# A change to a kernel

A Trainium2 kernel in raw Bass. Each change is traced through the code before it is run; then its result is given, and at the end why.

## The inputs

From the reference program:

~~~python
kernel_name = 'mk_flamingo_gated_d2_seqx_r8_0cca89'
~~~

The reference program's inputs, by name, type and shape:

~~~text
x: float32 [2, 512, 128]
ctx_1024: float32 [2, 32, 128]
mask_Bx1xSxS2_bk1: bool [2, 1, 512, 32]
g_xattn: float32 [2]
g_ffn: float32 [2]
L0_xattn_Wq: float32 [128, 128]
L0_xattn_bq: float32 [128]
L0_xattn_Wk: float32 [128, 128]
L0_xattn_bk: float32 [128]
L0_xattn_Wv: float32 [128, 128]
L0_xattn_bv: float32 [128]
L0_xattn_Wo: float32 [128, 128]
L0_xattn_bo: float32 [128]
L0_ffn_gamma1: float32 [128]
L0_ffn_Wq: float32 [128, 128]
L0_ffn_bq: float32 [128]
L0_ffn_Wdown: float32 [128, 64]
L0_ffn_bdown: float32 [64]
L0_ffn_Wup: float32 [64, 256]
L0_ffn_bup: float32 [256]
L0_ffn_Wo: float32 [128, 128]
L0_ffn_bo: float32 [128]
L0_ffn_gamma2: float32 [128]
L0_ffn_Wg: float32 [128, 8]
L0_ffn_bg: float32 [8]
L0_ffn_We: float32 [8, 128, 128]
L1_xattn_Wq: float32 [128, 128]
L1_xattn_bq: float32 [128]
L1_xattn_Wk: float32 [128, 128]
L1_xattn_bk: float32 [128]
L1_xattn_Wv: float32 [128, 128]
L1_xattn_bv: float32 [128]
L1_xattn_Wo: float32 [128, 128]
L1_xattn_bo: float32 [128]
L1_ffn_Wr: float32 [128, 64]
L1_ffn_br: float32 [64]
L1_ffn_Wup: float32 [64, 128, 32]
L1_ffn_bup: float32 [64, 32]
L1_ffn_Wgate: float32 [64, 128, 32]
L1_ffn_bgate: float32 [64, 32]
L1_ffn_Wdown: float32 [64, 32, 128]
L1_ffn_bdown: float32 [64, 128]
~~~

## The kernel

This version passes the check below. Parts that the changes do not touch are left out, as marked.

~~~python
from contextlib import ExitStack
import concourse.bass as bass
from concourse import mybir
ALU = mybir.AluOpType
ACT = mybir.ActivationFunctionType
AX = mybir.AxisListType
F32 = mybir.dt.float32
F32R = mybir.dt.float32r
U8 = mybir.dt.uint8
def at_least(eng, sem, value):
    if value > 0:
        eng.wait_ge(sem, value)
# ... lines 13 to 21 left out
def gated_layers(nc, a, out):
# ... lines 23 to 26 left out
    T = B * S
    P = 128
    NT = T // P
    TB = S // P
    L = a["L0_ffn_Wdown"].shape[1]
    E0 = a["L0_ffn_We"].shape[0]
    E1, _, EH = a["L1_ffn_Wup"].shape
    G = 64
    NG = T // G
    BUDGET = NG * 16
    NC = E1 * EH // P
    EC = P // EH
# ... lines 39 to 41 left out
    SC = float(HD) ** -0.5
    HALF = T // 2
    GH = HALF // G
    assert P == D and B == 2 and HALF == S == 512 and 2 * E1 == P and H * C == 512
    with ExitStack() as ctx:
# ... lines 47 to 52 left out
        def before(name, shape, dt=F32):
# ... lines 54 to 60 left out
        brow = sb("brow", [P, 8 * D + E0 + E1])
# ... lines 62 to 70 left out
        we = sb("we", [P, E0, D])
        wr = sb("wr", [P, E1])
        w_up_gate = sb("w_up_gate", [P, 2, E1, EH])
        wup, wgate = w_up_gate[:, 0], w_up_gate[:, 1]
        wdn = sb("wdn", [P, NC, D])
        bdn = sb("bdn", [P, 2, D])
        bug_in = sb("bug_in", [2 * NC, P])
        bug = sb("bug", [P, 2, NC])
# ... lines 79 to 88 left out
        less = sb("less", [P, HALF])
# ... lines 90 to 93 left out
        sel = sb("sel", [P, NC, P], F32R)
        halfcol = sb("halfcol", [P, 2])
        products = before("products", [P, 2, 2, H * H * HD])
        hg_high = sb("hg_high", [P, NC // 2, T])
        assert 2 * 2 * H * H * HD == NC // 2 * T
        hg_low = sb("hg_low", [P, NC // 2, T])
        early = hg_low[:, :, :].rearrange("p c t -> p (c t)")
        def hidden_values(c, b):
            return (hg_low, hg_high)[c // (NC // 2)][:, c % (NC // 2), b * HALF:(b + 1) * HALF]
        taken = [0]
        def shared(*dims):
# ... lines 105 to 109 left out
            assert taken[0] <= NC // 2 * T
# ... lines 111 to 114 left out
        wT = [sb(f"wT{l}", [P, 4, D]) for l in (0, 1)]
# ... lines 116 to 133 left out
        yT = sb("yT", [P, 3, 2, P])
# ... lines 135 to 142 left out
        oT = sb("oT", [P, 3, 2, D])
# ... lines 144 to 146 left out
        eB = sb("eB", [P, 2, H * H])
        xp = sb("xp", [P, 2, D])
        sq = sb("sq", [P, D])
        ssq = sb("ssq", [P, NT])
        lns = sb("lns", [P, NT])
        rms = sb("rms", [P, NT])
        h2 = sb("h2", [P, 2, D])
        h2T = sb("h2T", [P, P])
        gmx = sb("gmx", [P, NT])
        gex = sb("gex", [P, 2, E0])
        gsum = sb("gsum", [P, NT])
        grec = sb("grec", [P, NT])
        rmx = sb("rmx", [P, NT])
        rex = sb("rex", [P, 2, E1])
        rsum = sb("rsum", [P, NT])
        rrec = sb("rrec", [P, NT])
        rsc = sb("rsc", [P, TB, 2, E1])
        rT = sb("rT", [P, HALF])
        sorts = sb("sorts", [P, 2, HALF])
        sort = [sorts[:, i, :] for i in (0, 1)]
        gs = sb("gs", [P, GH])
        gmin = sb("gmin", [P, GH])
        allgs = sb("allgs", [P, 2 * HALF])
        small = sb("small", [P, 16, GH])
        tied = sb("tied", [P, 2, GH], mybir.dt.bfloat16)
        st2 = sb("st2", [P, 8])
        gt = sb("gt", [P, HALF])
        other = gt
        cum = sb("cum", [P, HALF])
        eq = sb("eq", [P, HALF])
        fs = sb("fs", [P, HALF])
        silu = sb("silu", [P, 4, HALF])
        e = (e0, silu[:, 0:2, :])
# ... lines 180 to 185 stand in the diff
        fsr = sb("fsr", [P, 2, HALF], F32R)
        hgate = allgs[:, :].rearrange("p (e d) -> p e d", e=E0)
        hgateT = gsb[:, 0:2, :].rearrange("p a t -> p (a t)")
        rden = sb("rden", [P, 2, TB])
        scale3 = sb("scale3", [P, 2, TB])
        fT = sb("fT", [P, T])
        diag = fT[:, :].rearrange("p (c q) -> p c q", c=GH)
        res = allgs[:, :].rearrange("p (t d) -> p t d", t=NT)
        pTA, pTB, pS0, pS1, pE0, pE1, pO, pW = [bank(n) for n in ("pTA", "pTB", "pS0", "pS1", "pE0", "pE1", "pO", "pW")]
        pS, pE = (pS0, pS1), (pE0, pE1)
        BC = (pS0, pS1, pTA, pTB)
        score_ps = pE1[:, 0:H * H]
        oraw = pE1[:, 2 * P:3 * P]
        xp_ps = pE1[:, 3 * P:4 * P]
        ld_x = [sem("ld_x0"), sem("ld_x1")]
        ld_ctx = sem("ld_ctx")
        ld_w = [[sem(f"ld_w{l}k"), sem(f"ld_w{l}qvo")] for l in (0, 1)]
        ld_gate = sem("ld_gate")
        ld_b = [sem("ld_b0"), sem("ld_b1")]
        ld_rows = [sem(f"ld_rows{k}") for k in range(3)]
        ld_mask = sem("ld_mask")
        ld_ffn0 = sem("ld_ffn0")
        ld_ffn1 = sem("ld_ffn1")
        ld_up = sem("ld_up")
        ld_bug = sem("ld_bug")
        stored = sem("stored")
        rows_zero = sem("rows_zero")
        eps_set = sem("eps_set")
        bdn_zero = sem("bdn_zero")
        consts = sem("consts")
        sel_done = sem("sel_done")
        pool_steps = sem("pool_steps")
        vec_steps = sem("vec_steps")
# ... lines 219 to 259 left out
        late_up_ps = sem("late_up_ps")
        late_gate_ps = sem("late_gate_ps")
        late_silu_done = sem("late_silu_done")
        late_gate_done = sem("late_gate_done")
# ... lines 264 to 275 left out
        allgs_done = sem("allgs_done")
# ... lines 277 to 313 left out
                CS7 CP4 CV6 DL3 CP5 DN4 CV7 CP6 DN5 DL4 CP7 DN6 DL5 DW3 DN7 DW4 DL6 DW5 DL7 DW6 DW7
            """,
            "gpsimd": """
                KB0 SC0 BN0 BN1 BQ0 BN2 BQ1 BA0 BA1 BN3 BQ2 BN4 BQ3 BA2 BN5 BA3 BQ4 CN0 BQ5 BA4 BN6 CN1 BA5 BQ6 BN7 CN2 BQ7
                BA6 CN3 BA7 CN4 CN5 CN6 CN7
            """,
        }
        ORDER = {engine: [word.partition("+") for word in words.split()] for engine, words in ORDER.items()}
        SPARE = {(word[:2], int(word[2:])): int(n) for word, _, n in ORDER["tensor"] if n}
        ORDER = {engine: [(word[:2], int(word[2:])) for word, _, _ in words] for engine, words in ORDER.items()}
        IN_BANK = {"TA": "AY AQ BY CY CQ DY", "TB": "SU AO BO BT CO", "S": "AS BK CS DL",
                   "E": "AT BX BZ CT", "O": "AV BM CV", "W": "SV AP BP BL CP"}
        place, use, uses = {}, {}, {}
        for group, steps_in in IN_BANK.items():
            names = ("S0", "S1") if group == "S" else (group,)
            for k, step in enumerate(s for s in ORDER["tensor"] if s[0] in steps_in.split()):
                place[step], use[step] = names[k % len(names)], k // len(names)
                uses[place[step]] = use[step] + 1
        filled = {name: sem(f"filled_{name}") for name in uses}
        emptied = {name: sem(f"emptied_{name}") for name in uses}
        score_bank = {"S0": pS0, "S1": pS1}
        bank_of = dict(score_bank, TA=pTA, TB=pTB, E=pE0, O=pO, W=pW)
        spare_values = ones[:, 0:256].bitcast(mybir.dt.bfloat16)
        def bank_free(pe, step, t):
            at_least(pe, emptied[place[step, t]], use[step, t])
        def in_bank(eng, step, t):
            if t >= 0:
                eng.wait_ge(filled[place[step, t]], use[step, t] + 1)
        def read_out(eng, step, t):
            eng.wait_ge(emptied[place[step, t]], use[step, t] + 1)
        LAST = 4
        def down_bank(b, j):
            if b == 0 or j < 2:
# ... lines 347 to 361 stand in the diff
        SCORE_PARTS = ((pTB, slice(0, 3 * P)), (pTA, slice(3 * P, TB * P)))
        SORT = []
        k = 2
        while k <= HALF:
            SORT.append((k, None))
            j = k // 4
            while j >= 1:
                SORT.append((k, j))
                j //= 2
            k *= 2
        MERGE = [(HALF, HALF // 2), (HALF, HALF // 4), (HALF, HALF // 8)]
        assert MERGE[-1][1] == G
        block = ctx.enter_context(nc.Block())
        @block.sync
        def _(sp):
            def col(name):
                return a[name].rearrange("(n a) -> n a", a=1)
            def row(name):
                return a[name].rearrange("(a n) -> a n", a=1)
            def attention_weight(l, i):
                sp.dma_start(w_in[l][:, i, :], a[f"L{l}_xattn_" + ("Wq", "Wk", "Wv", "Wo")[i]]).then_inc(
                    ld_w[l][int(i != 1)], 16)
            xr = a["x"].rearrange("b (t p) d -> p (b t) d", p=P)
            sp.dma_start(ctx_in[:, :], a["ctx_1024"].rearrange("b s d -> (b s) d")).then_inc(ld_ctx, 16)
            for i in (1, 0):
                attention_weight(0, i)
            sp.dma_start(x[:, 0:TB, :], xr[:, 0:TB, :]).then_inc(ld_x[0], 16)
            attention_weight(0, 2)
            attention_weight(0, 3)
            sp.dma_start(x[:, TB:NT, :], xr[:, TB:NT, :]).then_inc(ld_x[1], 16)
            for i in (1, 2, 0, 3):
                attention_weight(1, i)
            sp.dma_start(bcol[:, 2:3], col("L1_xattn_bq")).then_inc(ld_b[1], 16)
            sp.dma_start(bcol[:, 3:4], col("L1_xattn_bk")).then_inc(ld_b[1], 16)
            sp.wait_ge(rows_zero, 1)
            sp.dma_start(brow[0:1, BV1:BV1 + D], row("L1_xattn_bv")).then_inc(ld_rows[1], 16)
# ... lines 398 to 406 left out
            sp.dma_start(we[:, :, :], a["L0_ffn_We"].rearrange("e d f -> d e f")).then_inc(ld_ffn0, 16)
            for i, w in enumerate(("bup", "bgate")):
                sp.dma_start(bug_in[i * NC:(i + 1) * NC, :],
                             a["L1_ffn_" + w].rearrange("(c j) h -> c (j h)", j=EC)).then_inc(ld_bug, 16)
            for name, at, n in (("L0_ffn_bq", BQKV, D), ("L0_ffn_bo", BOF, D), ("L0_ffn_bg", BG, E0),
                                ("L1_xattn_bo", BO1, D), ("L1_ffn_br", BR, E1)):
                sp.dma_start(brow[0:1, at:at + n], row(name)).then_inc(ld_rows[2], 16)
# ... lines 414 to 416 left out
            sp.dma_start(wup[:, :, :], a["L1_ffn_Wup"].rearrange("e d h -> d e h")).then_inc(ld_up, 16)
            sp.dma_start(wgate[:, :, :], a["L1_ffn_Wgate"].rearrange("e d h -> d e h")).then_inc(ld_up, 16)
            sp.dma_start(wdn[:, :, :], a["L1_ffn_Wdown"].rearrange("(c j) h d -> (j h) c d", j=EC)).then_inc(ld_up, 16)
            sp.wait_ge(bdn_zero, 2)
            for b in range(2):
                sp.dma_start(bdn[b * E1:(b + 1) * E1, b, :], a["L1_ffn_bdown"]).then_inc(ld_up, 16)
# ... lines 423 to 428 left out
        def _(pool):
# ... lines 430 to 454 left out
            mask_from(swap[:, :], 0.0, (ALU.not_equal, 1.0, E1, [[-1, P]], 1), (ALU.not_equal, 1.0, -E1, [[-1, P]], 1))
            mask_from(samehalf[:, :].rearrange("p (b e) -> p b e", b=2), 1.0,
                      (ALU.is_ge, 0.0, 0, [[-E1, 2], [0, E1]], 1), (ALU.is_ge, 0.0, E1 - 1, [[E1, 2], [0, E1]], -1))
            mask_from(low2high[:, :].rearrange("p (b e) -> p b e", b=2), 1.0,
                      (ALU.is_ge, 0.0, E1 - 1, [[0, 2], [0, E1]], -1), (ALU.is_ge, 0.0, -1, [[1, 2], [0, E1]], 0))
# ... lines 460 to 464 left out
            mask_from(pair[:, :], 0.0, (ALU.not_equal, -0.5, 0, [[-1, P]], 1), (ALU.not_equal, -0.5, E1, [[-1, P]], 1),
                      (ALU.not_equal, -0.5, -E1, [[-1, P]], 1))
            mask_from(pair_eq[:, :], 0.0, (ALU.not_equal, -0.5, 0, [[-1, P]], 1), (ALU.not_equal, 0.5, E1, [[-1, P]], 1),
                      (ALU.not_equal, -0.5, -E1, [[-1, P]], 1))
            nc.gpsimd.memset(one_bf[:, :], 1.0)
            mask_from(halfcol[:, :], 1.0, (ALU.is_ge, 0.0, 0, [[-E1, 2]], 1), (ALU.is_ge, 0.0, E1 - 1, [[E1, 2]], -1))
            def scale_weights(_):
# ... lines 472 to 474 left out
                we2 = we[:, :, :].rearrange("p e f -> p (e f)")
# ... lines 476 to 508 left out
            for part in range(2):
                steps.wait()
                ins = nc.gpsimd.affine_select(out=spread_of, in_=spread_of.bitcast(F32), compare_op=ALU.not_equal, fill=1.0,
                                              base=-E1 * part, pattern=[[-EC, NC], [-1, EC], [0, EH]], channel_multiplier=1)
# ... lines 513 to 519 left out
        def _(act):
# ... lines 521 to 523 left out
            for i, g in enumerate(("g_xattn", "g_ffn")):
# ... lines 525 to 529 left out
            for name, at in (("L0_xattn_bv", BV0), ("L0_xattn_bo", BO0)):
                act.dma_start(brow[0:1, at:at + D], a[name].rearrange("(a n) -> a n", a=1)).then_inc(ld_rows[0], 16)
# ... lines 532 to 534 left out
            def setup0():
                act.wait_ge(setup_ps, 3)
                nc.scalar.activation(wT[0][:, 0, :], pE[0][:, 0:D], ACT.Copy).then_inc(wT_done, 1)
                nc.scalar.activation(wT[0][:, 2:4, :].rearrange("p i n -> p (i n)"), pE[0][:, D:3 * D],
# ... lines 539 to 542 left out
            def weights_ready(k):
                in_bank(act, "SU", k)
                if k == 0:
                    nc.scalar.activation(wT[1][:, 0:3, :].rearrange("p i n -> p (i n)"), pTB[:, P:P + 3 * D],
                                         ACT.Copy).then_inc(emptied["TB"], 1)
                elif k == 1:
                    steps.mark(nc.scalar.activation(wT[1][:, 3, :], pTB[:, P:2 * P], ACT.Copy))
                    act.wait_ge(ld_b[1], 32)
                    steps.mark(nc.scalar.mul(bqs[:, 1:2], bcol[:, 2:3], SC))
                    nc.scalar.activation(bug[:, :, :].rearrange("p i c -> p (i c)"), pTB[:, 2 * P:2 * P + 2 * NC],
                                         ACT.Copy).then_inc(emptied["TB"], 1)
                elif k == 2:
                    nc.scalar.activation(kT[1][:, :], pTB[:, P:P + B * C], ACT.Identity, bias=bcol[:, 3:4]).then_inc(kT_done[1], 1)
                    nc.scalar.activation(wdT[:, :], pTB[0:L, 2 * P:2 * P + D], ACT.Copy).then_inc(emptied["TB"], 1)
                elif k == 4:
                    kv = pTB[:, P:P + 2 * D].rearrange("p (g k d) -> p k g d", g=H, k=2)
# ... lines 559 to 562 left out
            def rstd_of(stage, t):
                n = stage * NT + t
                act.wait_ge(stats[stage], t + 1)
                logs = steps.mark(nc.scalar.activation(lnv[:, n:n + 1], mv[:, n, 1:2], ACT.Ln, bias=eps[:, 0:1]))
                steps.wait(logs)
                nc.scalar.activation(rstd[:, n:n + 1], lnv[:, n:n + 1], ACT.Exp, scale=-0.5).then_inc(rstd_done[stage], 1)
            def scales_b(t):
                n = NT + t
                act.wait_ge(stats[1], t + 1)
                log_u = steps.mark(nc.scalar.activation(lnu[:, t:t + 1], mv[:, n, 1:2], ACT.Ln, bias=eps[:, 1:2], scale=1.0 + 1e-6))
                log_v = steps.mark(nc.scalar.activation(lnv[:, n:n + 1], mv[:, n, 1:2], ACT.Ln, bias=eps[:, 0:1]))
# ... lines 574 to 578 left out
                nc.scalar.activation(ratio[:, t:t + 1], lnu[:, t:t + 1], ACT.Exp, bias=half_ln[:, t:t + 1],
                                     scale=0.5).then_inc(ratio_done, 1)
            def copy_yT(stage, t):
# ... lines 582 to 585 left out
                else:
                    in_bank(act, ("AQ", "BK", "CQ")[stage], t - 2)
                    dst = yT[:, stage, t % 2, :]
                nc.scalar.activation(dst, pTA[:, 0:P], ACT.Copy).then_inc(emptied["TA"], 1)
            def copy_q(l, t):
                in_bank(act, ("AQ", "CQ")[l], t)
                in_bank(act, ("AS", "CS")[l], t - 2)
                nc.scalar.activation(qT[:, l, t % 2, :], pTA[:, 256:256 + P], ACT.Identity,
                                     bias=bqs[:, l:l + 1], scale=SC).then_inc(emptied["TA"], 1)
# ... lines 595 to 601 left out
            def copy_oT(stage, t):
                in_bank(act, "ABC"[stage] + "O", t)
                in_bank(act, "ABC"[stage] + "P", t - 2)
                nc.scalar.activation(oT[:, stage, t % 2, :], pTB[:, 0:P], ACT.Copy).then_inc(emptied["TB"], 1)
# ... lines 606 to 615 left out
            def normalise_h2(t):
# ... lines 617 to 619 left out
                steps.mark(nc.scalar.activation(lns[:, t:t + 1], ssq[:, t:t + 1], ACT.Ln, bias=eps[:, 2:3], scale=1.0 / D))
# ... lines 621 to 625 left out
            def copy_h2T(t):
                in_bank(act, "BT", t)
                in_bank(act, "BL", t - 1)
                nc.scalar.activation(h2T[:, :], pTB[:, P:2 * P], ACT.Copy).then_inc(emptied["TB"], 1)
            def gate_exponentials(t):
                act.wait_ge(gmx_done, t + 1)
                nc.scalar.activation(gex[:, t % 2, :], pW[:, 256:256 + E0], ACT.Exp, bias=gmx[:, t:t + 1],
# ... lines 633 to 637 left out
                    ins = nc.scalar.activation(hgate[:, k, :], h2[:, t % 2, :], ACT.Copy, scale=gex[:, t % 2, k:k + 1])
                ins.then_inc(hgate_done[half], 1)
            def copy_hgT(half, t):
                in_bank(act, ("BX", "BZ")[half], t)
                in_bank(act, "BM", t - 1)
                nc.scalar.activation(hgateT[:, half * 512:(half + 1) * 512], pE0[:, :], ACT.Copy).then_inc(emptied["E"], 1)
            def router_exponentials(t):
                act.wait_ge(rmx_done, t + 1)
                at_least(act, rsc_done, t - 1)
                nc.scalar.activation(rex[:, t % 2, :], score_bank[place["DL", t]][:, 0:E1], ACT.Exp, bias=rmx[:, t:t + 1],
                                     accum_out=rsum[:, t:t + 1]).then_inc(emptied[place["DL", t]], 1)
            def rest_of_rstd(_):
                for t in range(TB, NT):
                    rstd_of(0, t)
            act.wait_ge(eps_set, 3)
            rstd_of(0, 0)
            setup0()
            for t in range(1, TB):
                rstd_of(0, t)
            for step, t in ORDER["scalar"]:
                {"XR": rest_of_rstd, "SU": weights_ready,
                 "AY": lambda t: copy_yT(0, t), "AQ": lambda t: copy_q(0, t), "AS": lambda t: exponentials(0, t),
                 "AT": lambda t: copy_eT(0, t), "AO": lambda t: copy_oT(0, t), "AP": scales_b,
                 "BY": lambda t: copy_yT(1, t), "BK": copy_qkv, "BR": head_exponentials, "BO": lambda t: copy_oT(1, t),
                 "BH": normalise_h2, "BT": copy_h2T, "BL": gate_exponentials,
                 "BF": lambda t: gate_inputs(0, t), "BG": lambda t: gate_inputs(1, t),
                 "BX": lambda t: copy_hgT(0, t), "BZ": lambda t: copy_hgT(1, t), "BM": lambda t: rstd_of(2, t),
                 "CY": lambda t: copy_yT(2, t), "CQ": lambda t: copy_q(1, t), "CS": lambda t: exponentials(1, t),
                 "CT": lambda t: copy_eT(1, t), "CO": lambda t: copy_oT(2, t), "CP": lambda t: rstd_of(3, t),
                 "DY": lambda t: copy_yT(3, t), "DL": router_exponentials}[step](t)
            for part, (bank, of) in enumerate(SCORE_PARTS):
                act.wait_ge(rT_ps, part + 1)
                nc.scalar.activation(rT[:, of], bank[:, of], ACT.Copy).then_inc(rT_done, 1)
# ... lines 671 to 679 stand in the diff
                at_least(act, hg_done, u - 3)
                nc.scalar.activation(silu[:, u % 4, :], pS[u % 2][:, :], ACT.Silu, bias=bug[:, 0, c:c + 1]).then_inc(silu_done, 1)
                if u == 2:
                    for bank, of in SCORE_PARTS:
# ... lines 684 to 695 stand in the diff
                if i > 0:
                    steps.wait(steps.n - 1)
                    nc.scalar.activation(larger_act[i - 1], larger_act[i - 1], ACT.Relu).then_inc(compared_act, 1)
            steps.wait()
            nc.scalar.activation(larger_act[BY_ACT - 1], larger_act[BY_ACT - 1], ACT.Relu).then_inc(compared_act, 1)
# ... lines 701 to 706 stand in the diff
        @block.tensor
        def _(pe):
            mm = nc.tensor.matmul
            transpose = nc.tensor.transpose
            def bias(dst, row):
                mm(dst, row0[:, :], row, start=True, stop=False)
            def values(l, b, dst):
                at = (BV0, BV1)[l]
                bias(dst, brow[:, at:at + D])
                return mm(dst, ctx4[:, b, :, :].rearrange("p j k -> p (j k)"), wT[l][:, 2, :], start=False, stop=True)
            pe.wait_ge(consts, 1)
            pe.wait_ge(ld_ctx, 16)
            transpose(pO[:, 0:B * C], ctx_in[:, :], ident[0:B * C, 0:B * C]).then_inc(setup_ps, 1)
            pe.wait_ge(ld_w[0][0], 16)
            transpose(pE1[:, 0:D], w_in[0][:, 1, :], ident[:, :]).then_inc(setup_ps, 1)
            pe.wait_ge(ctx_done, 2)
            pe.wait_ge(wk_done, 1)
            pe.wait_ge(ld_w[0][1], 48)
            for k, i in enumerate((0, 2, 3)):
                m = transpose(pE0[:, k * D:(k + 1) * D], w_in[0][:, i, :], ident[:, :])
            m.then_inc(setup_ps, 1)
            mm(pTA[:, 0:B * C], wT[0][:, 1, :], ctxT[:, :]).then_inc(setup_ps, 1)
            def keep_busy(step, t):
                if (step, t) in SPARE:
                    bank_free(pe, step, t)
                    for _ in range(SPARE[step, t]):
                        mm(bank_of[place[step, t]][:, :], spare_values[:, 0:P], spare_values)
            def values0(_):
                pe.wait_ge(ld_rows[0], 32)
                pe.wait_ge(consts, 2)
                pe.wait_ge(wT_done, 2)
                values(0, 0, pW[:, 0:D])
                values(0, 1, pW[:, D:2 * D]).then_inc(filled["W"], 1)
            def weights_ready(k):
                bank_free(pe, "SU", k)
                if k == 0:
                    pe.wait_ge(ld_w[1][0], 16)
                    pe.wait_ge(ld_w[1][1], 48)
                    for i in range(3):
                        m = transpose(pTB[:, P + i * D:P + (i + 1) * D], w_in[1][:, i, :], ident[:, :])
                elif k == 1:
                    pe.wait_ge(ld_bug, 32)
                    transpose(pTB[:, P:2 * P], w_in[1][:, 3, :], ident[:, :])
                    m = transpose(pTB[:, 2 * P:2 * P + 2 * NC], bug_in[:, :], ident[0:2 * NC, 0:2 * NC])
                elif k == 2:
                    read_out(pe, "SU", 0)
                    pe.wait_ge(ld_ffn0, 16 * 10)
                    mm(pTB[:, P:P + B * C], wT[1][:, 1, :], ctxT[:, :])
                    m = transpose(pTB[0:L, 2 * P:2 * P + D], fdown_in[:, :], ident[:, :])
                elif k == 3:
                    read_out(pe, "SU", 0)
                    pe.wait_ge(ld_rows[1], 16)
                    values(1, 0, pTB[:, P:P + D])
                    m = values(1, 1, pTB[:, P + D:P + 2 * D])
                elif k == 4:
                    read_out(pe, "SU", 2)
                    m = mm(pTB[:, P:P + 2 * D], wdT[:, :], fup_in[:, :])
                elif k == 5:
                    pe.wait_ge(ld_ffn0, 16 * 10)
                    m = mm(pTB[0:1, P:P + 2 * D], bdown_col[:, :], fup_in[:, :])
                m.then_inc(filled["TB"], 1)
            def transpose_y(stage, t):
# ... lines 769 to 773 left out
                transpose(pTA[:, 0:P], src, ident[:, :]).then_inc(filled["TA"], 1)
            def queries(l, t):
# ... lines 776 to 784 left out
                mm(pTA[:, 256:256 + P], wT[l][:, 0, :], yT[:, 2 * l, t % 2, :]).then_inc(filled["TA"], 1)
# ... lines 786 to 800 left out
            def attend(l, t):
# ... lines 802 to 807 left out
                for c in range(HC):
                    m = mm(pO[:, c * w9:(c + 1) * w9], eT[l][:, t % 2, c * P:(c + 1) * P],
                           vblk[l][:, b, c, :, :].rearrange("p j d -> p (j d)"))
                m.then_inc(filled["O"], 1)
            def transpose_o(stage, t):
# ... lines 813 to 817 left out
                transpose(pTB[:, 0:P], o[:, stage, t % 2, :], ident[:, :]).then_inc(filled["TB"], 1)
            def project_o(stage, t):
# ... lines 820 to 824 left out
                w = (wT[0][:, 3, :], fo[:, :], wT[1][:, 3, :])[stage]
                bias(pW[:, 0:D], brow[:, at:at + D])
                read_out(pe, step + "O", t)
                mm(pW[:, 0:D], oT[:, stage, t % 2, :], w, start=False, stop=True).then_inc(filled["W"], 1)
            def heads_qkv(t):
# ... lines 830 to 834 left out
                bias(bank[:, 0:3 * D], brow[:, BQKV:BQKV + 3 * D])
# ... lines 836 to 839 left out
                mm(bank[:, 0:3 * D], yT[:, 1, t % 2, :], wqkv[:, :], start=False, stop=True).then_inc(filled[place["BK", t]], 1)
            def transpose_h2(t):
                pe.wait_ge(h2_done, t + 1)
                bank_free(pe, "BT", t)
                transpose(pTB[:, P:2 * P], h2[:, t % 2, :], ident[:, :]).then_inc(filled["TB"], 1)
            def gate_logits(t):
                bank_free(pe, "BL", t)
                bias(pW[:, 256:256 + E0], brow[:, BG:BG + E0])
                read_out(pe, "BT", t)
                mm(pW[:, 256:256 + E0], h2T[:, :], wg[:, :], start=False, stop=True).then_inc(filled["W"], 1)
# ... lines 850 to 855 left out
            def experts(t):
                bank_free(pe, "BM", t)
                read_out(pe, "BX", t)
                read_out(pe, "BZ", t)
                for k in range(E0):
                    m = mm(pO[:, P:2 * P], hgateT[:, k * P:(k + 1) * P], we[:, k, :], start=k == 0, stop=k == E0 - 1)
                m.then_inc(filled["O"], 1)
            def router(t):
                bank = score_bank[place["DL", t]]
                bank_free(pe, "DL", t)
                bias(bank[:, 0:E1], brow[:, BR:BR + E1])
                read_out(pe, "DY", t)
                if t == 0:
                    pe.wait_ge(ld_ffn1, 16)
                mm(bank[:, 0:E1], yTD[:, t * P:(t + 1) * P], wr[:, :], start=False, stop=True).then_inc(filled[place["DL", t]], 1)
            for step, t in ORDER["tensor"]:
                keep_busy(step, t)
                {"SV": values0, "SU": weights_ready,
                 "AY": lambda t: transpose_y(0, t), "AQ": lambda t: queries(0, t), "AS": lambda t: scores(0, t),
                 "AT": lambda t: transpose_e(0, t), "AV": lambda t: attend(0, t), "AO": lambda t: transpose_o(0, t),
                 "AP": lambda t: project_o(0, t),
                 "BY": lambda t: transpose_y(1, t), "BK": heads_qkv, "BO": lambda t: transpose_o(1, t),
                 "BP": lambda t: project_o(1, t), "BT": transpose_h2, "BL": gate_logits,
                 "BX": lambda t: transpose_gated(0, t), "BZ": lambda t: transpose_gated(1, t), "BM": experts,
                 "CY": lambda t: transpose_y(2, t), "CQ": lambda t: queries(1, t), "CS": lambda t: scores(1, t),
                 "CT": lambda t: transpose_e(1, t), "CV": lambda t: attend(1, t), "CO": lambda t: transpose_o(2, t),
                 "CP": lambda t: project_o(2, t),
                 "DY": lambda t: transpose_y(3, t), "DL": router}[step](t)
            def transpose_scores(part, tiles):
                bank, of = SCORE_PARTS[part]
                pe.wait_ge(emptied[("TB", "TA")[part]], uses[("TB", "TA")[part]])
                pe.wait_ge(rsc_done, TB + of.stop // P)
                for j in tiles:
                    m = transpose(bank[:, j * P:(j + 1) * P], rsc[:, j, :, :].rearrange("p b e -> p (b e)"), ident[:, :])
                m.then_inc(rT_ps, 1)
# ... lines 891 to 905 stand in the diff
            transpose_scores(0, range(0, 3))
            transpose_scores(1, range(3, TB))
            for name, count in uses.items():
                pe.wait_ge(emptied[name], count)
            pe.wait_ge(oB_done, NT)
            pe.wait_ge(xp_copied, NT)
            pe.wait_ge(xp_done, NT)
            for u, (c, b) in enumerate(UNITS):
                at_least(pe, silu_done, u - 1)
                hidden_product(pS[u % 2][:, :], c, 0, b).then_inc(up_ps, 1)
                if u == 0:
                    continue
                at_least(pe, hg_done, u - 1)
# ... lines 919 to 925 stand in the diff
                    mm(pS[0][:, 0:columns], spare_values[:, 0:P], spare_values[:, 0:columns])
            pe.wait_ge(silu_done, len(UNITS))
# ... lines 928 to 942 stand in the diff
                else:
                    pe.wait_ge(compared_act, by_act + 1)
                    flags = larger_act[by_act]
# ... lines 946 to 954 stand in the diff
            keep_warm(2)
            pe.wait_ge(pick_vec, 2)
            tie, incl = tied[:, 0, :], tied[:, 1, :]
            mm(pW[:, 0:GH], upto[:, :], tie, start=True, stop=False)
            mm(pW[:, 0:GH], samehalf[:, :], incl, start=False, stop=False)
            mm(pW[:, 0:GH], low2high[:, :], incl[:, GH - 1:GH].to_broadcast([P, GH]), start=False, stop=True).then_inc(pick_ps, 1)
            keep_warm(4)
            pe.wait_ge(pick_vec, 3)
            mm(pO[:, 256:258], swap[:, :], st2[:, 2:4]).then_inc(pick_ps, 1)
            keep_warm(6)
            pe.wait_ge(pick_vec, 5)
# ... lines 966 to 976 stand in the diff
                if c == 0:
                    pe.wait_ge(fs_done, 2 * (b + 1))
                mm(BC[u % 4][:, :], sel[:, c, :], fsr[:, b, :]).then_inc(bc_ps, 1)
            for u in range(4):
                spread(u)
            for u, (c, b) in enumerate(TAIL):
                if u + 4 < len(TAIL):
                    spread(u + 4)
                if u == 5:
                    pe.wait_ge(fs_whole, 1)
                    for j in range(TB):
                        m = mm(pO[:, 2 * j:2 * j + 2], fs[:, j * P:(j + 1) * P], halfcol[:, :])
                    m.then_inc(den_ps, 1)
                if u >= len(TAIL) - LAST:
                    continue
                pe.wait_ge(h_done, u + 1)
                for j in range(TB):
                    tokens = slice(j * P, (j + 1) * P)
                    if c == NC - 1:
                        mm(down_bank(b, j), fs[:, tokens], bdn[:, b, :], start=False, stop=False)
                    m = mm(down_bank(b, j), hidden_values(c, b)[:, tokens], wdn[:, c, :],
                           start=c == 0 and (j == 0 or b == 1 and j >= 2), stop=c == NC - 1 and j == TB - 1)
                m.then_inc(down_used, 1)
            for j in range(TB):
                tokens = slice(j * P, (j + 1) * P)
                mm(down_bank(1, j), fs[:, tokens], bdn[:, 1, :], start=False, stop=False)
                for c in range(NC - LAST, NC):
                    if j == 0:
                        pe.wait_ge(h_done, NC + c + 1)
                    m = mm(down_bank(1, j), hidden_values(c, 1)[:, tokens], wdn[:, c, :], start=False,
                           stop=c == NC - 1 and j >= 1)
                m.then_inc(tile_done, 1)
        @block.vector
        def _(dve):
            v = nc.vector
            steps = Steps(dve, vec_steps)
            v.memset(brow[:, :], 0.0).then_inc(rows_zero, 1)
            for k, val in enumerate((1e-5, 1e-11, 1e-6)):
                v.memset(eps[:, k:k + 1], val).then_inc(eps_set, 1)
            v.memset(bdn[E1:P, 0, :], 0.0).then_inc(bdn_zero, 1)
            v.memset(bdn[0:E1, 1, :], 0.0).then_inc(bdn_zero, 1)
# ... lines 1018 to 1023 left out
            def setup0():
                dve.wait_ge(setup_ps, 1)
                v.tensor_copy(ctxT[:, :], pO[:, 0:B * C]).then_inc(ctx_done, 1)
                v.tensor_copy(ctx4[:, :, :, :], pO[:, 0:B * C].rearrange("p (b k) -> p b k", b=B).unsqueeze(2)
                              .to_broadcast([P, B, CH, C])).then_inc(ctx_done, 1)
                dve.wait_ge(setup_ps, 2)
                v.tensor_copy(wT[0][:, 1, :], pE[1][:, 0:D]).then_inc(wk_done, 1)
            def weights_ready(k):
                in_bank(dve, "SU", k)
                if k == 3:
                    for b in range(B):
                        masked_values(1, b, pTB[:, P + b * D:P + (b + 1) * D])
                    dve.wait_ge(vblk_done, 4)
                    v.memset(scale3[:, 0, 0:1], 0.0).then_inc(emptied["TB"], 1)
                elif k == 5:
                    kvp = pTB[0:1, P:P + 2 * D].rearrange("p (g k d) -> p k g d", g=H, k=2)
                    kvb = bup_row[:, :].rearrange("p (g k d) -> p k g d", g=H, k=2)
                    dve.wait_ge(ld_ffn0, 16 * 10)
                    steps.mark(v.tensor_tensor(brow[0:1, BQKV + D:BQKV + 2 * D].rearrange("p (g d) -> p g d", g=H),
                                               kvp[:, 0], kvb[:, 0], ALU.add))
                    steps.wait()
                    v.tensor_tensor(brow[0:1, BQKV + 2 * D:BQKV + 3 * D].rearrange("p (d g) -> p g d", g=H),
                                    kvp[:, 1], kvb[:, 1], ALU.add).then_inc(emptied["TB"], 1)
            def values0(_):
                dve.wait_ge(consts, 2)
                in_bank(dve, "SV", 0)
                for b in range(B):
                    masked_values(0, b, pW[:, b * D:(b + 1) * D])
# ... lines 1052 to 1054 left out
            def statistics(stage, *tiles):
# ... lines 1056 to 1058 left out
                for k, t in enumerate(tiles):
# ... lines 1060 to 1092 left out
            def attended(l, t):
                s, stage = "AC"[l], 2 * l
                o9 = pO[:, 0:H * HC9].rearrange("p (h d) -> p h d", h=H)
# ... lines 1096 to 1107 left out
            def attention_added(l, t):
                s = "AC"[l]
                in_bank(dve, s + "P", t)
                v.scalar_tensor_tensor(out=x[:, t, :], in0=pW[:, 0:D], scalar=tg[:, l:l + 1], in1=x[:, t, :],
# ... lines 1112 to 1146 left out
            def heads_added(t):
# ... lines 1148 to 1152 left out
                v.scalar_tensor_tensor(out=xp_ps, in0=yAB[:, t, :], scalar=ratio[:, t:t + 1], in1=pW[:, 0:D],
# ... lines 1154 to 1159 left out
            def gate_maximum(t):
                in_bank(dve, "BL", t)
                v.tensor_reduce(gmx[:, t:t + 1], pW[:, 256:256 + E0], AX.X, ALU.max, negate=True).then_inc(gmx_done, 1)
            def experts_added(t):
# ... lines 1164 to 1168 left out
                v.scalar_tensor_tensor(out=x[:, t, :], in0=pO[:, P:2 * P], scalar=grec[:, t:t + 1], in1=x[:, t, :],
# ... lines 1170 to 1172 left out
            def router_maximum(t):
                in_bank(dve, "DL", t)
                v.tensor_reduce(rmx[:, t:t + 1], score_bank[place["DL", t]][:, 0:E1], AX.X, ALU.max,
# ... lines 1176 to 1187 left out
            v.tensor_scalar(kT[0][:, :], pTA[:, 0:B * C], bcol[:, 1:2], None, ALU.add).then_inc(kT_done[0], 1)
# ... lines 1189 to 1215 left out
            def hidden_units(first, last):
                for u in range(first, last):
# ... lines 1218 to 1220 left out
                    v.scalar_tensor_tensor(out=hidden_values(c, b), in0=pE[u % 2][:, :], scalar=bug[:, 1, c:c + 1],
# ... lines 1222 to 1233 left out
            lo, hi = slice(0, E1), slice(E1, P)
# ... lines 1235 to 1258 left out
            for f in range(2 * GH - BY_ACT):
                b, c = divmod(f, GH)
                dve.wait_ge(allgs_done, b + 2)
                at_least(dve, counted, f - FLAGS + 1)
                v.tensor_scalar(larger[:, f % FLAGS, :], allgs[:, b * HALF:(b + 1) * HALF], gs[:, c:c + 1], None,
                                ALU.is_lt).then_inc(compared, 1)
            dve.wait_ge(counted, 2 * GH)
            steps.mark(v.tensor_copy(count, pE0[:, 0:GH]))
# ... lines 1267 to 1276 left out
            steps.mark(v.tensor_reduce(st2[:, 1:2], pO[:, 0:P], AX.X, ALU.max))
# ... lines 1278 to 1280 left out
            v.tensor_tensor_scan(incl, ones[:, 0:GH], tie, 0.0, ALU.mult, ALU.add).then_inc(pick_vec, 1)
            dve.wait_ge(pick_ps, 2)
            steps.mark(v.scalar_tensor_tensor(out=key, in0=pW[:, 0:GH], scalar=-1.0, in1=tie, op0=ALU.add, op1=ALU.mult))
# ... lines 1284 to 1293 left out
            v.tensor_tensor(thr, pO[:, 256:257], st2[:, 2:3], ALU.min).then_inc(pick_vec, 1)
            dve.wait_ge(pick_vec, 4)
            v.tensor_scalar(eq[:, :], rT[:, :], thr, None, ALU.is_equal, ALU.add, accum_out=st2[:, 5:6]).then_inc(pick_vec, 1)
            steps.mark(v.tensor_scalar(room, pO[:, 257:258], st2[:, 3:4], -float(G), ALU.add, ALU.mult))
            dve.wait_ge(pick_vec, 5)
            steps.wait()
            steps.mark(v.tensor_tensor_scan(cum[:, :], ones[:, :], eq[:, :], -float(NG * G) + HALF, ALU.mult, ALU.add))
            dve.wait_ge(pick_ps, 4)
            steps.mark(v.tensor_tensor(need, room, pW[:, 0:1], ALU.subtract))
            steps.wait()
            steps.mark(v.scalar_tensor_tensor(out=eq[:, :], in0=cum[:, :], scalar=need, in1=eq[:, :],
                                              op0=ALU.is_le, op1=ALU.mult))
            steps.wait()
            dve.wait_ge(compared_thr, 1)
            v.scalar_tensor_tensor(out=gt[:, :], in0=less[:, :], scalar=-1.0, in1=eq[:, :], op0=ALU.mult,
                                   op1=ALU.max).then_inc(mask_done, 1)
            dve.wait_ge(mask_done, 1)
            dve.wait_ge(rT_low, 1)
            def chosen_scores(b):
                of = slice(b * E1, (b + 1) * E1)
                for part in range(2):
                    v.tensor_tensor(fsr[part * E1:(part + 1) * E1, b, :], gt[of, :],
                                    split_scores[of, part, :].bitcast(F32), ALU.mult).then_inc(fs_done, 1)
            chosen_scores(0)
            dve.wait_ge(hg_done, len(UNITS))
            def results(b):
                if b == 0:
                    dve.wait_ge(down_used, NC)
                for j in range(TB):
                    t = b * TB + j
                    if b == 1:
                        dve.wait_ge(tile_done, max(2, j + 1))
                    v.scalar_tensor_tensor(out=res[:, t, :], in0=down_bank(b, j),
                                           scalar=rden[:, b, j:j + 1], in1=x[:, t, :],
                                           op0=ALU.mult, op1=ALU.add).then_inc(res_done, 1)
            late_product = {}
            for u, (c, b) in enumerate(TAIL):
                if (c, b) in LATE:
                    steps.wait(late_product[c, b])
                dve.wait_ge(bc_ps, u + 1)
                part = hidden_values(c, b)
# ... lines 1335 to 1342 stand in the diff
                    late_product[LATE[i]] = steps.mark(v.tensor_tensor(part, late_silu[i], part, ALU.mult))
                if u == 9:
                    dve.wait_ge(den_ps, 1)
                    steps.mark(v.tensor_scalar(rden[:, :, :], pO[:, 0:2 * TB].rearrange("p (j b) -> p b j", b=2),
                                               1e-6, None, ALU.add))
                    steps.wait()
                    steps.mark(v.reciprocal(scale3[:, :, :], rden[:, :, :]))
                    steps.wait()
                    steps.mark(v.tensor_scalar(rden[:, :, :], scale3[:, :, :], tg[:, 3:4], None, ALU.mult))
                    steps.wait()
                if u == NC + 6:
                    results(0)
            results(1)
def kernel(**inputs):
    import numpy as _np
    import concourse.bacc as _bacc
    from concourse import mybir as _mybir
    from concourse.bass_utils import run_bass_kernel_spmd as _run
    nc = _bacc.Bacc("TRN2", target_bir_lowering=False, num_devices=1)
    arrays, args = {}, {}
    for name, value in inputs.items():
        arr = _np.ascontiguousarray(value)
        arrays[f"in_{name}"] = arr
        args[name] = nc.dram_tensor(f"in_{name}", arr.shape, _mybir.dt.from_np(arr.dtype), kind="ExternalInput").ap()
    out = nc.dram_tensor("out_0", inputs["x"].shape, _mybir.dt.float32, kind="ExternalOutput").ap()
    gated_layers(nc, args, out)
    r = _run(nc, [arrays], core_ids=[0])
    return r.results[0]["out_0"]
~~~

## The check

Each version is built for the chip and then run in the instruction-level simulator with its race detector on. The run must end, and the outputs must be finite and agree with the reference within bounds. A version can fail by a data race, a semaphore race, a deadlock, NaN or inf, wrong values, a read of memory that it has not written, or a refusal by the build. The simulator fills memory that was never written with NaN and refuses most reads of bytes that still belong to an earlier tile. The race detector takes semaphore waits and drains, with what follows from them, as order. Queue order serves between TensorE's matmuls and transposes, except in the row-tile case below; on another engine it does not order a compute instruction's write after an earlier compute instruction's read, whatever the distance. It also counts as data races, when nothing orders them, two engines on one PSUM bank and 32-partition quadrant, reads included; two matmuls from different row tiles of one tiling mode into one bank and quadrant; and two Pool instructions in which different Q7 cores both read or both write the same 16 partitions, the cores being counted from each operand's start partition. A wait on an engine's compute instruction covers its earlier compute instructions. Most reads of SBUF or PSUM bytes last written under another tensor's name are refused, padding included.

## Change 1, to the kernel above

~~~diff
--- before.py
+++ after.py
@@ -180,6 +180,10 @@
         eT = (eT0, silu[:, 2:4, :])
         gsb = sb("gsb", [P, 3, HALF])
         FLAGS, BY_ACT = 6, 3
+        BY_VECTOR = 2 * GH - BY_ACT
+        FLAG_ORDER = list(range(BY_VECTOR))
+        for i in range(BY_ACT):
+            FLAG_ORDER.insert(len(FLAG_ORDER) - BY_ACT + i, BY_VECTOR + i)
         larger = gsb[:, :, :].rearrange("p a t -> p (a t)").bitcast(mybir.dt.bfloat16).rearrange("p (k t) -> p k t", k=FLAGS)
         larger_act = [t.bitcast(mybir.dt.bfloat16) for t in (less[:, 0:HALF // 2], less[:, HALF // 2:], eq[:, HALF // 2:])]
         split_scores = sb("split_scores", [P, 2, HALF], F32R)
@@ -347,15 +351,15 @@
                 return pE[b][:, j * P:(j + 1) * P]
             return (pW, pO)[j - 2][:, P:2 * P]
         TAIL = [(c, b) for b in range(2) for c in range(NC)]
-        LATE = [(c, 1) for c in range(NC - 8, NC)]
+        LATE = [(c, 1) for c in range(NC - 11, NC)]
         UNITS = [(c, b) for c in range(NC) for b in range(2) if (c, b) not in LATE]
-        LATE_INSIDE = 6
-        late_silu = [wide[:, k, :] for wide in (we[:, :, :].rearrange("p (k e) d -> p k (e d)", k=2),
-                                                wup[:, 0:E1 // 2, :].rearrange("p (k e) h -> p k (e h)", k=2),
-                                                wgate[:, 0:E1 // 2, :].rearrange("p (k e) h -> p k (e h)", k=2))
-                     for k in range(2)]
-        late_silu[2:2] = [w[:, :, :].rearrange("p i n -> p (i n)") for w in wT]
-        LATE_BANKS = ((pO, pW), (pTA, pTB))
+        LATE_INSIDE, LATE_SORT = 5, 8
+        late_silu = [we[:, k * TB:(k + 1) * TB, :].rearrange("p e d -> p (e d)") for k in range(2)]
+        late_silu += [w[:, :, :].rearrange("p i n -> p (i n)") for w in wT]
+        late_silu += [brow[:, k * HALF:(k + 1) * HALF] for k in range(2)]
+        late_silu += [t[:, 0:2, :, :].rearrange("p a b n -> p (a b n)") for t in (yT, o, oT)]
+        late_silu += [w[:, 0:HALF // EH, :].rearrange("p e h -> p (e h)") for w in (wup, wgate)]
+        LATE_BANKS = ((pO, pW), (pTA, pTB)) * 4 + ((pS1, pE1), (pTA, pTB), (pS1, pE1))
         def late_with(u):
             i = u * LATE_INSIDE // len(UNITS)
             return i if (u + 1) * LATE_INSIDE // len(UNITS) > i else None
@@ -671,9 +675,9 @@
             def late_unit(i):
                 c, b = LATE[i]
                 act.wait_ge(late_up_ps, i + 1)
-                nc.scalar.activation(late_silu[i], LATE_BANKS[i % 2][0][:, :], ACT.Silu, bias=bug[:, 0, c:c + 1]).then_inc(late_silu_done, 1)
+                nc.scalar.activation(late_silu[i], LATE_BANKS[i][0][:, :], ACT.Silu, bias=bug[:, 0, c:c + 1]).then_inc(late_silu_done, 1)
                 act.wait_ge(late_gate_ps, i + 1)
-                nc.scalar.activation(hidden_values(c, b), LATE_BANKS[i % 2][1][:, :], ACT.Identity,
+                nc.scalar.activation(hidden_values(c, b), LATE_BANKS[i][1][:, :], ACT.Identity,
                                      bias=bug[:, 1, c:c + 1]).then_inc(late_gate_done, 1)
             for u, (c, b) in enumerate(UNITS):
                 act.wait_ge(up_ps, u + 1)
@@ -684,12 +688,14 @@
                         nc.scalar.activation(split_scores[:, 0, of], bank[:, of], ACT.Copy).then_inc(rT_high, 1)
                 if late_with(u) is not None:
                     late_unit(late_with(u))
-            for i in range(LATE_INSIDE, len(LATE)):
+            for i in range(LATE_INSIDE, LATE_SORT):
                 late_unit(i)
             for part, (bank, at, n) in enumerate(((pTA, 0, 256), (pW, 256, 256), (pTB, 512, 512))):
                 act.wait_ge(allgs_ps, part + 1)
                 nc.scalar.activation(allgs[:, at:at + n], bank[:, 0:n], ACT.Copy).then_inc(allgs_done, 1)
             act.wait_ge(allgs_done, 3)
+            late_unit(8)
+            late_unit(9)
             for i in range(BY_ACT):
                 c = GH - BY_ACT + i
                 steps.mark(nc.scalar.activation(larger_act[i], allgs[:, HALF:], ACT.Sign, bias=gs[:, c:c + 1], scale=-1.0))
@@ -701,6 +707,7 @@
             act.wait_ge(pick_vec, 4)
             nc.scalar.activation(less[:, :], rT[:, :], ACT.Sign, bias=st2[:, 6:7], scale=-1.0,
                                  accum_out=st2[:, 4:5]).then_inc(compared_thr, 1)
+            late_unit(10)
             orr = out.rearrange("b (t p) d -> p (b t) d", p=P)
             act.wait_ge(res_done, 7)
             act.dma_start(orr[:, 6:7, :], res[:, 6:7, :]).then_inc(stored, 16)
@@ -891,15 +898,22 @@
             def hidden_product(dst, c, which, b):
                 weights = (wup, wgate)[which][:, c * EC:(c + 1) * EC, :].rearrange("p j h -> p (j h)")
                 return mm(dst, weights, yTD[:, b * HALF:(b + 1) * HALF])
-            def late_unit(i):
+            def late_up(i):
                 c, b = LATE[i]
                 at_least(pe, late_silu_done, i - 1)
                 if i == 1:
                     pe.wait_ge(rT_done, 2)
                     pe.wait_ge(rT_high, 2)
-                hidden_product(LATE_BANKS[i % 2][0][:, :], c, 0, b).then_inc(late_up_ps, 1)
+                if i == 9:
+                    pe.wait_ge(allgs_done, 3)
+                hidden_product(LATE_BANKS[i][0][:, :], c, 0, b).then_inc(late_up_ps, 1)
+            def late_gate(i):
+                c, b = LATE[i]
                 at_least(pe, late_gate_done, i - 1)
-                hidden_product(LATE_BANKS[i % 2][1][:, :], c, 1, b).then_inc(late_gate_ps, 1)
+                hidden_product(LATE_BANKS[i][1][:, :], c, 1, b).then_inc(late_gate_ps, 1)
+            def late_unit(i):
+                late_up(i)
+                late_gate(i)
             pe.wait_ge(ld_up, 16 * 5)
             pe.wait_ge(emptied["E"], uses["E"])
             hidden_product(pE[0][:, :], *UNITS[0][:1], 1, UNITS[0][1]).then_inc(gate_ps, 1)
@@ -919,7 +933,7 @@
                 hidden_product(pE[u % 2][:, :], c, 1, b).then_inc(gate_ps, 1)
                 if late_with(u) is not None:
                     late_unit(late_with(u))
-            for i in range(LATE_INSIDE, len(LATE)):
+            for i in range(LATE_INSIDE, LATE_SORT):
                 late_unit(i)
             def keep_warm(n, columns=HALF):
                 for _ in range(n):
@@ -928,15 +942,15 @@
             keep_warm(4)
             pe.wait_ge(rT_done, 2)
             pe.wait_ge(rT_high, 2)
-            pe.wait_ge(late_silu_done, len(LATE))
-            pe.wait_ge(late_gate_done, len(LATE))
+            pe.wait_ge(late_silu_done, LATE_SORT)
+            pe.wait_ge(late_gate_done, LATE_SORT)
             dg = diag.rearrange("p c q -> p (c q)")
             for part, (bank, at, n) in enumerate(((pTA, 0, 256), (pW, 256, 256), (pTB, 512, 512))):
                 pe.wait_ge(diag_done, part + 1)
                 mm(bank[:, 0:n], ones[:, 0:P], dg[:, at:at + n]).then_inc(allgs_ps, 1)
             pe.wait_ge(hg_done, len(UNITS))
-            for f in range(2 * GH):
-                by_act = f - (2 * GH - BY_ACT)
+            for n, f in enumerate(FLAG_ORDER):
+                by_act = f - BY_VECTOR
                 if by_act < 0:
                     pe.wait_ge(compared, f + 1)
                     flags = larger[:, f % FLAGS, :]
@@ -946,9 +960,12 @@
                 for k in range(TB):
                     c = f // GH * TB + k
                     m = mm(pE0[:, c:c + 1], flags[:, k * P:(k + 1) * P], one_bf[:, :],
-                           start=f == 0 and k == 0, stop=f == 2 * GH - 1 and k == TB - 1)
+                           start=n == 0 and k == 0, stop=n == 2 * GH - 1 and k == TB - 1)
                 m.then_inc(counted, 1)
-                keep_warm(1, 3 * P)
+                if f in (3, 6, 9, 12):
+                    (late_up, late_gate)[f // 3 % 2 == 0](8 + (f - 3) // 6)
+                elif f < 3 or f > 12:
+                    keep_warm(1, 3 * P)
             keep_warm(2)
             pe.wait_ge(pick_vec, 1)
             mm(pO[:, 0:P], ones[:, 0:P], eq[:, 0:P]).then_inc(pick_ps, 1)
@@ -966,11 +983,14 @@
             pe.wait_ge(compared_thr, 1)
             mm(pW[:, 0:1], pair[:, :], st2[:, 4:5], start=True, stop=False)
             mm(pW[:, 0:1], pair_eq[:, :], st2[:, 5:6], start=False, stop=True).then_inc(pick_ps, 1)
-            keep_warm(15)
+            late_unit(10)
+            keep_warm(6)
             pe.wait_ge(silu_done, len(UNITS))
             pe.wait_ge(hg_done, len(UNITS))
             pe.wait_ge(sel_done, 1)
             pe.wait_ge(allgs_done, 3)
+            pe.wait_ge(late_silu_done, len(LATE))
+            pe.wait_ge(late_gate_done, len(LATE))
             def spread(u):
                 c, b = TAIL[u]
                 at_least(pe, h_done, u - 3)
@@ -1335,8 +1355,8 @@
                 v.tensor_tensor(part, BC[u % 4][:, :], part, ALU.mult).then_inc(h_done, 1)
                 if u == 4:
                     chosen_scores(1)
-                if 10 <= u < 10 + 2 * len(LATE) and u % 2 == 0:
-                    i = (u - 10) // 2
+                if 3 <= u < 3 + 2 * len(LATE) and u % 2 == 1:
+                    i = (u - 3) // 2
                     if i == 0:
                         dve.wait_ge(late_gate_done, len(LATE))
                     part = hidden_values(*LATE[i])
~~~

### Trace

1. Hunks in order.
- Setup: `BY_VECTOR = 2 * GH - BY_ACT`, and a new `FLAG_ORDER` list.
- Tables: `LATE` grows from 8 to 11 units; `LATE_INSIDE, LATE_SORT = 5, 8`; `late_silu` now lies in `we`, `wT`, `brow`, `yT`, `o`, `oT`, `wup`, `wgate`; `LATE_BANKS` has 11 entries.
- ACT `late_unit`: banks indexed by `i`.
- ACT: the second late loop stops at `LATE_SORT`; units 8 and 9 come after `allgs_done` 3; unit 10 after `compared_thr`.
- PE: `late_unit` splits into `late_up` and `late_gate`; a wait on `allgs_done` is added for `i == 9`.
- PE: waits on late semaphores become 8; the flag loop walks `FLAG_ORDER`; start and stop use `n`; late products go in at f = 3, 6, 9, 12.
- PE: `late_unit(10)` after `pick_ps`, fewer warm matmuls, full late waits before `spread`.
- DVE: late products move to odd u from 3.

2. Sizes. The assert gives `HALF == 512`, so T = 1024, and with G = 64, `GH = HALF // G` = 8. `BY_VECTOR` = 16 - 3 = 13. `P == D` = 128 and TB = 4. `2 * E1 == P` gives E1 = 64. `LATE` starts at `NC - 11`; NC = `E1 * EH // P` = 16, and it does not enter the order or the waits of the flag loop.

3. `FLAG_ORDER` by hand. It begins as 0..12, length 13.
- i = 0: insert 13 at 13 - 3 + 0 = 10, giving 0..9, 13, 10, 11, 12.
- i = 1: insert 14 at 14 - 3 + 1 = 12, giving 0..9, 13, 10, 14, 11, 12.
- i = 2: insert 15 at 15 - 3 + 2 = 14, giving 0..9, 13, 10, 14, 11, 15, 12.
All 16 flags appear once. Flag 13 is at n = 10 and flag 12 at n = 15, the last place.

4. Does the vector slot reuse survive the new order? DVE waits `at_least(dve, counted, f - FLAGS + 1)`. For f = 12 this is 7, covering places n = 0..6, which hold flags 0..6. Slot 12 % 6 = 0 was last used by flag 6. For f = 6 the wait is 1, covering flag 0. The first ten places are unchanged, so every reuse is covered.

5. Start and stop: `start=n == 0 and k == 0` falls on flag 0, and `stop=n == 2 * GH - 1` on flag 12. Within the loop the other matmuls go to pS0 (warm), pS1, pE1, pTA and pTB, none of them pE0, so the `has_written` bits in pE0's bank are not cleared midway. Closed.

6. Which late product runs at which f? `(late_up, late_gate)[f // 3 % 2 == 0](8 + (f - 3) // 6)`:
- f = 3: 1 % 2 == 0 is False, so `late_up(8)`.
- f = 6: True, `late_gate(8 + 0)`.
- f = 9: False, `late_up(8 + 1)` = `late_up(9)`.
- f = 12: True, `late_gate(8 + 9 // 6)` = `late_gate(9)`.
The test is on f, not on n. So `late_gate(9)` is issued after flag 12's four matmuls, at n = 15.

7. Can PE get to n = 15? At n = 10, f = 13, `by_act = f - BY_VECTOR` = 0, so the else branch runs `pe.wait_ge(compared_act, by_act + 1)`, a wait for 1. The question is what ACT needs before its first `compared_act`.

8. ACT's stream after the copies: `act.wait_ge(allgs_done, 3)`, `late_unit(8)`, `late_unit(9)`, then the `BY_ACT` loop. Its only increments of `compared_act` are on the Relu of i = 1, the Relu of i = 2 and the last Relu, all behind `late_unit(9)`. In that unit: `act.wait_ge(late_up_ps, i + 1)` is 10, met by f = 9 at n = 9. Then `act.wait_ge(late_gate_ps, i + 1)` is 10 as well.

9. Who raises `late_gate_ps` to 10? Only `late_gate` increments it, one per call. Units 0..4 run beside `UNITS` and 5..7 in the second loop, giving 8; `late_gate(8)` at f = 6 makes 9; the tenth is `late_gate(9)` at n = 15. PE stands at n = 10 waiting for `compared_act` 1. ACT waits for `late_gate_ps` 10 with its Sign and Relu instructions behind it. Each waits on the other.

10. Could another path open it? ACT's waits stand in its own instruction stream, and the Trainium skill describes ScalarE's queue as strict FIFO, so no later Relu passes the stuck wait. On TensorE the skill lets only LDWEIGHTS be pulled ahead, while matmuls keep program order, so `late_gate(9)` cannot pass flag 13's matmuls. DVE adds nothing to either semaphore; after its 13 flags it stops at `dve.wait_ge(counted, 2 * GH)`, with `counted` at 10. The cycle holds on every schedule.

11. Is anything met earlier? Before the loop, unit 8's bank pS1 is free: PE has passed `pe.wait_ge(silu_done, len(UNITS))`, covering ACT's last read of it. pE1 is covered by `pe.wait_ge(hg_done, len(UNITS))`. For unit 9, `pe.wait_ge(allgs_done, 3)` covers ACT's reads of pTA and pTB. Does unit 8 add to `late_up` correctly? `at_least(pe, late_silu_done, 7)` is already met by the wait for `LATE_SORT` = 8.

12. New `late_silu` places used before the hang are 0..9. `brow[:, 0:512]` and `[:, 512:1024]` fit in 8 * D + E0 + E1 columns. brow's last printed PE reader is the router bias; ACT's `router_exponentials` follows the `filled` count of the same bank through `rmx_done`, so ACT is past those reads. `yT` stages 0 and 1 have 2 * 2 * 128 = 512 elements; `oT` likewise. `o`'s declaration is left out, so its shape is not judged; its readers are the transposes which ACT's `copy_oT` waited for through `filled`. `late_silu[9]` in `wup` takes the first experts, whose products were finished before `silu_done` reached its total. Nothing printed here fails first.

13. Later changes, `late_unit(10)` and the earlier DVE products, lie beyond the hang and cannot be met before it.

14. Ranking: the one certain fault is the cycle between PE at flag 13 (`compared_act` 1) and ACT in `late_unit(9)` (`late_gate_ps` 10). It does not depend on timing. The forecast is a deadlock in the flag counting loop.

Verdict before the run: it deadlocks (chance of passing: 2 in 100).

### Result

The version deadlocked.

~~~text
DeadlockException: Deadlock detected!
simulate(): machine quiescent with 63 timeline(s) still parked — deadlock:
  core 0 I-1187: parked on SemWait { wait: SyncWait { sync_type: semaphore, id: 177, ant_name: Some("late_gate_ps"), wait_mode: sem_ge_imm, wait_value: Some(10), wait_reg: None }, receive_overhead_ns: 8 }
  core 0 I-2514: parked on SemWait { wait: SyncWait { sync_type: semaphore, id: 183, ant_name: Some("compared_act"), wait_mode: sem_ge_imm, wait_value: Some(1), wait_reg: None }, receive_overhead_ns: 29 }
[cut]
~~~

## Trying a fix

Step 9 found this: `late_gate_ps` waiting for 10 is ACT in `late_unit(9)`, and `compared_act` waiting for 1 is PE at flag 13. The message is cut after these two. The tenth gate product must precede place 10 in `FLAG_ORDER`; keeping ACT's order keeps the planned overlap.

~~~diff
--- before.py
+++ after.py
@@ -963,6 +963,6 @@
                            start=n == 0 and k == 0, stop=n == 2 * GH - 1 and k == TB - 1)
                 m.then_inc(counted, 1)
-                if f in (3, 6, 9, 12):
-                    (late_up, late_gate)[f // 3 % 2 == 0](8 + (f - 3) // 6)
+                if f in (3, 5, 7, 9):
+                    (late_up, late_gate)[(f - 3) // 2 % 2](8 + (f - 3) // 4)
                 elif f < 3 or f > 12:
                     keep_warm(1, 3 * P)
~~~

The four calls become up 8, gate 8, up 9 and gate 9 at flags 3, 5, 7 and 9, all before flag 13. Their waits need at most 8 late completions, already met, and `allgs_done` 3, which ACT reaches first. Each product is still issued once and the banks are unchanged. The remaining risk is a fault behind the hang: `late_silu` now overlays older tensors, and the longer `LATE` list writes other hidden units early, partly over declarations left out. Chance of passing: 84 in 100.

The patched version passed the check.

The run confirms that both waits are now met and that `late_unit(10)` and the overlaid tensors pass this check; the patched version was not run on a chip. The patch cures the fault and adds no wait. It gives up part of the spacing: the late products stand at flags 3, 5, 7 and 9, so flags 10 to 12 have neither a late product nor a `keep_warm`. Moving ACT's `late_unit(9)` behind the last Relu, which follows the `BY_ACT` loop, would break the same cycle from the other side.

## Why change 1 failed

The deciding rule comes from the code: two waits deadlock when the only source of each stands behind the other in its engine's stream. The Trainium skill adds that ScalarE's queue is strict FIFO and that TensorE keeps matmuls in program order, so a chip would hang too (not run). Before the change, PE issued every late unit and waited for `len(LATE)` on both late semaphores before the flag loop, so no late product stood behind a flag.

The trace in hindsight. The forecast was right. Steps 6 to 9 decided it, and they hold in a recount: `FLAG_ORDER` is 0..9, 13, 10, 14, 11, 15, 12, and `late_gate_ps` stands at 8 + 1 = 9 when PE stops.

Step 12 left `o` unjudged because its declaration is left out, and step 13 left `late_unit(10)` and the earlier DVE products unexamined. The deadlock itself does not settle those; the patched version passed the check with those lines unchanged.

To carry over. When work is interleaved into two engines' streams, compare the actual issue order on both: here flag 12 came last, so the product tied to it waited on flags which the other engine would make only after that product.
